# A change to a kernel

A Trainium2 kernel in Tile. Each change is traced through the code before it is run; then its result is given, and at the end why.

## The inputs

The reference program's inputs, by name, type and shape:

~~~text
x: float32 [128, 128, 128, 1]
L0_tok_w1: float32 [8, 8, 1, 64]
L0_tok_g1: float32 [64]
L0_tok_b1: float32 [64]
L0_tok_m1: float32 [64]
L0_tok_v1: float32 [64]
L0_tok_w2: float32 [4, 4, 64, 256]
L0_tok_g2: float32 [256]
L0_tok_b2: float32 [256]
L0_tok_m2: float32 [256]
L0_tok_v2: float32 [256]
L0_attn_Wq: float32 [256, 256]
L0_attn_Wk: float32 [256, 256]
L0_attn_Wv: float32 [256, 256]
L0_attn_w_mlp: float32 [32]
L0_attn_b_mlp: float32 [1]
L0_ffn_norm_w: float32 [256]
L0_ffn_router_w: float32 [4, 256]
L0_ffn_router_b: float32 [4]
L0_ffn_qkv_w: float32 [4, 192, 64]
L0_ffn_proj_w: float32 [4, 64, 64]
L0_ffn_proj_b: float32 [4, 64]
L0_ffn_out_w: float32 [256, 256]
L1_attn_Wq: float32 [256, 256]
L1_attn_bq: float32 [256]
L1_attn_Wk: float32 [256, 256]
L1_attn_bk: float32 [256]
L1_attn_Wv: float32 [256, 256]
L1_attn_bv: float32 [256]
L1_ffn_gate_w: float32 [256, 8]
L1_ffn_gate_b: float32 [8]
L1_ffn_w1: float32 [8, 256, 1024]
L1_ffn_b1: float32 [8, 1024]
L1_ffn_w2: float32 [8, 1024, 256]
L1_ffn_b2: float32 [8, 256]
~~~

## The kernel

This version passes the check below. Parts that the changes do not touch are left out, as marked.

~~~python
from contextlib import ExitStack
import numpy as np
import concourse.bass as bass
import concourse.tile as tile
from concourse import mybir
from concourse.bass_types import dram_disjoint_views
from concourse.masks import make_identity
from concourse._compat import with_exitstack
F32 = mybir.dt.float32
I32 = mybir.dt.int32
AF = mybir.ActivationFunctionType
ALU = mybir.AluOpType
AX = mybir.AxisListType
PSUM = bass.MemoryType.PSUM
DRAM = bass.MemoryType.DRAM
P = 128
B = 128
T = 64
D = 256
LN_EPS = 1e-5
BN_EPS = 1e-3
E, CAP, F = 8, 1280, 1024
class Ctx:
    def __init__(self, tc, const):
        nc = tc.nc
        self.tc, self.nc = tc, nc
        self.gf = const.tile([P, T], F32, name="gf")
        self.sidx = const.tile([P, T], I32, name="sidx")
        self.gidx = const.tile([P, T], I32, name="gidx")
        self.ident = const.tile([P, P], F32, name="ident")
        make_identity(nc, self.ident)
        self.nhalf = const.tile([P, T], F32, name="nhalf")
        nc.vector.memset(self.nhalf, -0.5)
    def buffers(self, big):
        self.x0 = big.tile([P, B * T], F32, name="x0")
        self.x1 = big.tile([P, B * T], F32, name="x1")
    def halves(self, order):
        return [x.rearrange("p (t b) -> p t b", b=B) for x in (self.x0, self.x1)]
def bcast(ap, axis, n):
    v = ap.unsqueeze(axis)
    shape = list(v.shape)
    shape[axis] = n
    return v.to_broadcast(shape)
def ln_stats(c, pool, src, n, tag):
    nc = c.nc
    mv = pool.tile([P, n, 2], F32, tag=f"mv{tag}", name=f"mv{tag}")
    rs = pool.tile([P, n], F32, tag=f"rs{tag}", name=f"rs{tag}")
    st = pool.tile([P, n, 6], F32, tag=f"st{tag}", name=f"st{tag}")
    for i in range(n):
        nc.vector.bn_stats(st[:, i, :], src[:, i, :])
    for i in range(n):
        nc.vector.bn_aggr(mv[:, i, :], st[:, i, :])
    nc.vector.tensor_scalar_add(rs, mv[:, :, 1], LN_EPS)
    nc.gpsimd.tensor_tensor(rs, rs, c.nhalf[:, :n], ALU.pow)
    return mv, rs
def ln_chunk(c, pool, src, n, dst, tag):
    mv, rs = ln_stats(c, pool, src, n, tag)
    for i in range(n):
        c.nc.vector.tensor_scalar(
            dst[:, i, :], src[:, i, :], mv[:, i, 0:1], rs[:, i : i + 1], ALU.subtract, ALU.mult
        )
def transpose_chunk(c, psum, xn, t0, n, order):
    nc = c.nc
    dst = c.halves(order)
    for fc in range(2):
        for i0 in range(0, n, 4):
            pt = psum.tile([P, 4, B], F32, tag="pt", name="pt")
            for i in range(4):
                nc.tensor.transpose(pt[:, i, :], xn[:, i0 + i, fc * P : (fc + 1) * P], c.ident)
            nc.scalar.copy(dst[fc][:, t0 + i0 : t0 + i0 + 4, :], pt)
def tokenizer(c, x, w1, bn1, w2, bn2):
    tc, nc, h2 = c.tc, c.nc, c.h2
    with (
        tc.tile_pool(name="tw", bufs=1) as wp,
        tc.tile_pool(name="tx", bufs=3) as xp,
        tc.tile_pool(name="ta", bufs=6) as ap_,
        tc.tile_pool(name="tp1", bufs=3, space=PSUM) as ps1,
        tc.tile_pool(name="tp2", bufs=4, space=PSUM) as ps2,
    ):
        w1bd = wp.tile([P, P], F32, name="w1bd")
        nc.gpsimd.memset(w1bd, 0.0)
        bnv1 = wp.tile([P, 4], F32, name="bnv1")
        bnv2 = wp.tile([P, 4, 4], F32, name="bnv2")
# ... lines 84 to 86 left out
        w2s = wp.tile([P, 8, D], F32, name="w2s")
# ... lines 88 to 91 left out
        def scale_offset(bnv, shape, name):
            s = wp.tile(shape, F32, name=f"s{name}")
            o = wp.tile(shape, F32, name=f"o{name}")
            nc.vector.tensor_scalar_add(s, bnv(3), BN_EPS)
            nc.gpsimd.tensor_tensor(s, s, c.nhalf[:, 0 : shape[1]], ALU.pow)
            nc.vector.tensor_mul(s, s, bnv(0))
            nc.vector.tensor_mul(o, bnv(2), s)
            nc.vector.tensor_sub(o, bnv(1), o)
            return s, o
        s1, o1 = scale_offset(lambda i: bnv1[:, i : i + 1], [P, 1], "1")
        s2, o2 = scale_offset(lambda i: bnv2[:, i, :], [P, 4], "2")
        inner, outer = {}, {}
        def conv1(ph):
            xt = xp.tile([P, 8, B], F32, tag="xt", name="xt")
            nc.sync.dma_start(xt, x[ph])
            a = ap_.tile([P, 8, B], F32, tag="a", name="a")
            d = ap_.tile([P, 8, B], F32, tag="d", name="d")
            for hf in range(2):
                pa = ps1.tile([P, 4, B], F32, tag="pa", name="pa")
                nc.tensor.matmul(pa, w1bd, xt[:, hf * 4 : hf * 4 + 4, :], start=True, stop=True)
                nc.scalar.activation(
                    a[:, hf * 4 : hf * 4 + 4, :], pa, AF.Identity, bias=o1, scale=s1
                )
            nc.gpsimd.memset(d[0:64, 0, :], 0.0)
            nc.gpsimd.memset(d[64:128, 7, :], 0.0)
            nc.vector.tensor_copy(d[0:64, 1:8, :], a[64:128, 0:7, :])
            nc.vector.tensor_copy(d[64:128, 0:7, :], a[0:64, 1:8, :])
            inner[ph], outer[ph] = a, d
        def conv2(oh):
            rows = [(kh, 2 * oh - 1 + kh) for kh in range(4) if 0 <= 2 * oh - 1 + kh < 16]
            taps = [(k * 4 + kh, src[ph]) for kh, ph in rows for k, src in ((0, inner), (1, outer))]
            for ab in range(4):
                pc = ps2.tile([P, 8, B // 2], F32, tag="pc", name="pc")
                for n, (k, src) in enumerate(taps):
                    for par in range(2):
                        r = slice(par * 64, par * 64 + 64)
                        nc.tensor.matmul(
                            pc[r],
                            w2s[:, k, ab * 64 : ab * 64 + 64],
                            src[:, :, r],
# ... lines 132 to 134 left out
                f = ab // 2 * 128 + oh * 16 + ab % 2 * 8
                o, i = h2[:, :, f : f + 8], pc.rearrange("p w n -> p n w")
                if ab % 2:
                    nc.vector.tensor_scalar(
                        o, i, s2[:, ab : ab + 1], o2[:, ab : ab + 1], ALU.mult, ALU.add
                    )
                else:
                    nc.scalar.activation(
                        o, i, AF.Identity, bias=o2[:, ab : ab + 1], scale=s2[:, ab : ab + 1]
                    )
        for ph in range(16):
            conv1(ph)
            if ph >= 2 and ph % 2 == 0:
                conv2(ph // 2 - 1)
        conv2(7)
def relu_attention(c, wqkv, wmlp, bmlp):
    tc, nc, h2 = c.tc, c.nc, c.h2
    NB = 16
    NP = NB // 2
    with (
        tc.tile_pool(name="aw", bufs=1) as wp,
        tc.tile_pool(name="an", bufs=2) as np_,
        tc.tile_pool(name="ab", bufs=2) as bp,
        tc.tile_pool(name="aat", bufs=1) as atp,
        tc.tile_pool(name="amv", bufs=3) as mvp,
        tc.tile_pool(name="amg", bufs=5) as mgp,
        tc.tile_pool(name="ae", bufs=3) as ep,
        tc.tile_pool(name="aps", bufs=2, space=PSUM) as pss,
        tc.tile_pool(name="apc", bufs=2, space=PSUM) as psc,
        tc.tile_pool(name="apq", bufs=3, space=PSUM) as psq,
        tc.tile_pool(name="apt", bufs=1, space=PSUM) as pst,
    ):
        w = wp.tile([P, 2, 3 * D], F32, name="w")
        nc.sync.dma_start(w, wqkv.rearrange("(c p) n -> p c n", p=P))
        wide = wp.tile([P, 2, 56], F32, name="wide")
        nc.gpsimd.memset(wide, 0.0)
        for g in range(8):
            nc.sync.dma_start(wide[g % 4 * 32 : g % 4 * 32 + 32, g // 4, 24 + g : 25 + g], wmlp)
        bm = wp.tile([P, 1], F32, name="bm")
        nc.sync.dma_start(bm, bmlp.partition_broadcast(P))
        def summed(dst, i, hf, part, start, stop):
            j, s = i % 4 * 32, 24 - i // 4 * 8
            nc.tensor.matmul(
                dst[j : j + 32], wide[:, hf, s : s + 32], part, start=start, stop=stop
            )
        def direct(i, hf):
            return i // 4 == 2 or (i // 4 == 3 and (hf == 0 or i % 4 == 2))
        def prepare(b0, blk):
            p0 = b0 // 2
            blk.xT = xT = bp.tile([P, 2, NP, P], F32, tag="xT", name="xT")
            blk.k = k = bp.tile([P, 2, NB, T], F32, tag="k", name="k")
            blk.v = v = bp.tile([P, NP, D], F32, tag="v", name="v")
            mv, rs = ln_stats(c, np_, h2[:, p0 : p0 + NP, :], NP, "a")
            nb = np_.tile([P, NP], F32, tag="nb", name="nb")
            nc.vector.scalar_tensor_tensor(nb, mv[:, :, 0], -1.0, rs, ALU.mult, ALU.mult)
            yield
            for n0 in range(0, NP, 2):
                xn = np_.tile([P, 2, D], F32, tag="xn", name="xn")
# ... lines 193 to 197 left out
                pt = psq.tile([P, 2, 2, P], F32, tag="pq", name="pt")
                for fc in range(2):
                    for n in range(2):
                        nc.tensor.transpose(pt[:, fc, n], xn[:, n, fc * P : fc * P + P], c.ident)
                nc.scalar.copy(xT[:, :, n0 : n0 + 2], pt)
                if n0 == 2:
                    yield
            yield
            for s in range(0, NP, 4):
                for fo in range(2):
                    pq = psq.tile([P, 8, T], F32, tag="pq", name="pk")
                    for fi in range(2):
                        nc.tensor.matmul(
                            pq.rearrange("p i t -> p (i t)"),
                            w[:, fi, D + fo * P : D + (fo + 1) * P],
                            xT[:, fi, s : s + 4, :].rearrange("p n t -> p (n t)"),
                            start=(fi == 0),
                            stop=(fi == 1),
                        )
                    nc.scalar.copy(k[:, fo, 2 * s : 2 * s + 8], pq)
                yield
            for i in range(0, NP, 2):
                pv = psq.tile([P, 2, D], F32, tag="pq", name="pv")
                for j in range(2):
                    for fi in range(2):
# ... lines 223 to 228 left out
                        )
                nc.scalar.copy(v[:, i : i + 2], pv)
                if i == 2:
                    yield
            pk = psq.tile([P, T], F32, tag="pq", name="pkb")
            for i0 in range(0, NB, 4):
                for hf in range(2):
                    for i in range(i0, i0 + 4):
                        js = [(n, f) for n in range(i % 4, NB, 4) for f in range(2)]
                        js = [(n, f) for n, f in js if not direct(n // 2 * 2, f)]
                        if (i, hf) in js:
                            summed(pk, i, hf, k[:, hf, i], (i, hf) == js[0], (i, hf) == js[-1])
            blk.kb = kb = bp.tile([P, T], F32, tag="kb", name="kb")
            nc.vector.tensor_scalar(kb, pk, -1.0, bm, ALU.mult, ALU.add)
            yield
        def scores(blk, q0):
            pq = psc.tile([P, 2, NB, 8], F32, tag="pc", name="pc")
            xi = blk.xT.rearrange("p c n (b t) -> p c (n b) t", b=2)
            for fo in range(2):
                for fi in range(2):
                    nc.tensor.matmul(
                        pq[:, fo],
                        w[:, fi, fo * P : (fo + 1) * P],
                        xi[:, fi, :, q0 : q0 + 8],
                        start=(fi == 0),
                        stop=(fi == 1),
                    )
            q = ep.tile([P, 2, NB // 2, 8], F32, tag="q", name="q")
            nc.scalar.copy(q, pq[:, :, NB // 2 :])
            blk.sc[q0] = sc = pss.tile([P, 8, T], F32, tag="sc", name="sc")
            nc.tensor.matmul(sc, c.ident, bcast(blk.kb, 1, 8), start=True, stop=False)
            def larger(pool, i, n, hf):
                m = pool.tile([P, n, 8, T], F32, tag="m", name="m")
                nc.vector.tensor_tensor(
                    m, bcast(pq[:, hf, i : i + n], 3, T), bcast(blk.k[:, hf, i : i + n], 2, 8), ALU.max
                )
                return m
            def difference(i, hf):
                m = mgp.tile([P, 2, 8, T], F32, tag="m", name="m")
                s = i - NB // 2
                nc.gpsimd.tensor_tensor(
                    m, bcast(q[:, hf, s : s + 2], 3, T), bcast(blk.k[:, hf, i : i + 2], 2, 8), ALU.subtract
                )
                nc.scalar.activation(m, m, AF.Relu)
                return m
            for n, (i0, hf) in enumerate(((0, 0), (8, 0), (0, 1), (4, 0), (8, 1), (4, 1), (12, 0), (12, 1))):
                if not direct(i0, hf) and not direct(i0 + 2, hf):
                    m = larger(mvp, i0, 4, hf)
                    parts = [m[:, j] for j in range(4)]
                else:
                    ms = [
                        difference(i, hf) if direct(i, hf) else larger(mgp, i, 2, hf)
                        for i in (i0, i0 + 2)
                    ]
                    parts = [m[:, j] for m in ms for j in range(2)]
                for j in range(4):
                    summed(sc, i0 + j, hf, parts[j], False, n == 7)
                yield
        def tail(blk, q0):
            sc = blk.sc.pop(q0)
            e = ep.tile([P, 8, T], F32, tag="e", name="e")
            mx = ep.tile([P, 8], F32, tag="mx", name="mx")
            nc.vector.tensor_reduce(mx, sc, AX.X, ALU.max)
            nc.vector.tensor_scalar_max(mx, mx, 0.0)
            nc.vector.scalar_tensor_tensor(e, sc, 0.0, bcast(mx, 2, T), ALU.max, ALU.subtract)
            nc.scalar.activation(e, e, AF.Exp)
            yield
            nc.vector.tensor_reduce(mx, e, AX.X, ALU.add)
            nc.vector.reciprocal(mx, mx)
            nc.gpsimd.tensor_mul(e, e, bcast(mx, 2, T))
            yield
            pt = pst.tile([P, 8, 64], F32, tag="pt", name="pt")
            rows = c.ident.rearrange("p (a b r) -> p b a r", b=2, r=32)
            for j in range(8):
                for par in range(2):
                    nc.tensor.matmul(
                        pt[par * 64 : par * 64 + 64, j], e[:, j], rows[:, par], start=True, stop=True
                    )
            if q0 == 0:
                blk.at = atp.tile([P, T, 64], F32, tag="at", name="at")
            nc.scalar.copy(blk.at[:, q0 : q0 + 8], pt)
            yield
        def finish(b0, blk):
            p0 = b0 // 2
            for hf in range(2):
                oT = np_.tile([P, NP, 2, T], F32, tag="oT", name="oT", bufs=1)
                po = [psq.tile([P, NP, T], F32, tag="pq", name="po") for _ in range(2)]
                for n in range(NP):
                    for g in range(4):
                        for par in range(2):
                            r = slice(par * 64, par * 64 + 64)
                            f = (hf * 4 + g) * 32
                            nc.tensor.matmul(
                                po[par][g * 32 : g * 32 + 32, n],
                                blk.v[r, n, f : f + 32],
                                blk.at[r, :, n % 2 * 32 + n // 2 * 8 + hf * 4 + g],
                                start=True,
                                stop=True,
                            )
                for par in range(2):
                    nc.scalar.copy(oT[:, :, par], po[par])
                for n0 in range(0, NP, 4):
                    pt = psq.tile([P, 4, P], F32, tag="pq", name="pto")
                    for n in range(4):
                        nc.tensor.transpose(
                            pt[:, n], oT[:, n0 + n].rearrange("p b t -> p (b t)"), c.ident
                        )
                    hv = h2[:, p0 + n0 : p0 + n0 + 4].rearrange("p n (d g) -> p n g d", g=8)
                    hv = hv[:, :, hf * 4 : hf * 4 + 4]
                    nc.vector.tensor_add(hv, hv, pt.rearrange("p n (g d) -> p n g d", d=32))
                yield
        class Block:
            def __init__(self):
                self.sc = {}
        def run(steps):
            for _ in steps:
                pass
        blocks = {0: Block()}
        run(prepare(0, blocks[0]))
        after, ending = iter(()), iter(())
        for b0 in range(0, B, NB):
            blk = blocks[b0]
            nxt = iter(())
            if b0 + NB < B:
                blocks[b0 + NB] = Block()
                nxt = prepare(b0 + NB, blocks[b0 + NB])
            for q0 in range(0, T, 8):
                for n, _ in enumerate(scores(blk, q0)):
                    if n in (1, 3, 5):
                        next(after, None)
                    if n in (6, 7):
                        next(ending, None)
                    if n == 6 and q0 > 0:
                        next(nxt, None)
                run(after)
                after = tail(blk, q0)
                if q0 == 0:
                    run(ending)
            run(nxt)
            ending = finish(b0, blk)
        run(after)
        run(ending)
def expert_attention(c, hd, normw, wr, br, wqkv, wproj, bproj, wout):
    tc, nc, h2 = c.tc, c.nc, c.h2
    SCALE = float(1.0 / np.sqrt(np.float32(32)))
    NP = B // 2
    with tc.tile_pool(name="fw", bufs=1) as wp:
        nw = wp.tile([P, 2], F32, name="nw")
        nc.sync.dma_start(nw, normw)
        wrs = wp.tile([P, 2, 4], F32, name="wrs")
        nc.sync.dma_start(wrs, wr.rearrange("(c p) e -> p c e", p=P))
        brs = wp.tile([P, 4], F32, name="brs")
        nc.sync.dma_start(brs, br.partition_broadcast(P))
        w = wp.tile([P, 3 * D], F32, name="w")
        for k in range(2):
            nc.sync.dma_start(w[k * 64 : k * 64 + 64, :], wqkv)
        wp_s = wp.tile([P, 2, 64], F32, name="wp_s")
        nc.scalar.dma_start(wp_s, wproj.rearrange("(c p) o -> p c o", p=P))
        bp = wp.tile([P, 64], F32, name="bp")
        nc.gpsimd.memset(bp, 0.0)
        nc.scalar.dma_start(bp[0:4, :], bproj)
        wo = wp.tile([P, 2, D], F32, name="wo")
        nc.scalar.dma_start(wo, wout.rearrange("(c p) n -> p c n", p=P))
        with (
            tc.tile_pool(name="fv", bufs=1) as vp,
            tc.tile_pool(name="fq", bufs=2) as qp,
            tc.tile_pool(name="fe", bufs=3) as ep,
            tc.tile_pool(name="fn", bufs=2) as np_,
            tc.tile_pool(name="fb", bufs=2) as bp_,
            tc.tile_pool(name="fps", bufs=4, space=PSUM) as pss,
            tc.tile_pool(name="fpy", bufs=2, space=PSUM) as psy,
            tc.tile_pool(name="fpq", bufs=2, space=PSUM) as psq,
        ):
            vbs, gTs = [], []
            for k in range(2):
                vb = vp.tile([P, 2, 4, 4, 2, 33], F32, name=f"vb{k}")
                nc.gpsimd.memset(vb, 0.0)
                for eh in range(2):
                    nc.gpsimd.memset(vb[eh * 64 : eh * 64 + 64, :, :, :, eh, 32:33], 1.0)
                vbs.append(vb)
                gT = vp.tile([P, P], F32, name=f"gT{k}")
                nc.gpsimd.memset(gT, 0.0)
                gTs.append(gT)
            NB = 8
            def prepare(p0):
                xT = bp_.tile([P, 2, NB, P], F32, tag="xT", name="xT")
                gate = bp_.tile([P, NB, 4], F32, tag="gate", name="gate")
                hc = h2[:, p0 : p0 + NB, :]
                x = np_.tile([P, NB, D], F32, tag="x", name="x")
                ln_chunk(c, np_, hc, NB, x, "a")
                nc.gpsimd.tensor_add(hc, hc, x)
                ln_chunk(c, np_, x, NB, x, "b")
                for n0 in range(0, NB, 4):
                    for fc in range(2):
                        pt = psq.tile([P, 4, P], F32, tag="pq", name="ptx")
                        for n in range(4):
                            nc.tensor.transpose(pt[:, n], x[:, n0 + n, fc * P : fc * P + P], c.ident)
                        nc.scalar.activation(
                            xT[:, fc, n0 : n0 + 4], pt, AF.Copy, scale=nw[:, fc : fc + 1]
                        )
                pg = psy.tile([P, NB, 4], F32, tag="py", name="pg")
                for n in range(NB):
                    for fc in range(2):
                        nc.tensor.matmul(
                            pg[:, n, :], xT[:, fc, n], wrs[:, fc, :], start=(fc == 0), stop=(fc == 1)
                        )
                gm = np_.tile([P, NB], F32, tag="gm", name="gm")
                nc.vector.tensor_add(gate, pg, bcast(brs, 1, NB))
                nc.vector.tensor_reduce(gm, gate, AX.X, ALU.max)
                nc.vector.tensor_sub(gate, gate, bcast(gm, 2, 4))
                nc.scalar.activation(gate, gate, AF.Exp)
                nc.vector.tensor_reduce(gm, gate, AX.X, ALU.add)
                nc.vector.reciprocal(gm, gm)
                nc.vector.tensor_mul(gate, gate, bcast(gm, 2, 4))
                return xT, gate
            blocks = {0: prepare(0)}
            for p in range(NP):
                vb, gT = vbs[p % 2], gTs[p % 2]
                if p % NB == 4 and p + 4 < NP:
                    blocks[p + 4] = prepare(p + 4)
                xT, gate = blocks[p // NB * NB]
                pn = p % NB
                qk = qp.tile([P, 4, 2, 2, P], F32, tag="qk", name="qk")
                for cq in range(4):
                    r = slice(cq % 2 * 64, cq % 2 * 64 + 64)
                    pq = psq.tile([P, 2, 2, P], F32, tag="pq", name="pq")
                    for k in range(2):
                        for eh in range(2):
                            nc.tensor.matmul(
                                pq[:, k, eh, :],
                                w[r, k * D + eh * P : k * D + eh * P + P],
                                xT[r, cq // 2, pn],
                                start=True,
                                stop=True,
                            )
                    nc.scalar.copy(qk[:, cq], pq)
                for par in range(2):
                    r = slice(par * 64, par * 64 + 64)
                    pv = psq.tile([P, 2, 2, P], F32, tag="pq", name="pv")
                    for j in range(2):
                        for cc in range(2):
                            for eh in range(2):
                                nc.tensor.matmul(
                                    pv[eh * 64 : eh * 64 + 64, j, cc, :],
                                    xT[r, cc, pn, j * 64 : j * 64 + 64],
                                    w[r, 2 * D + eh * P : 2 * D + eh * P + P],
                                    start=True,
                                    stop=True,
                                )
                    for j in range(2):
                        for eh in range(2):
                            e_ = slice(eh * 64, eh * 64 + 64)
                            nc.any.tensor_copy(
                                vb[e_, j, par::2, :, eh, 0:32],
                                pv[e_, j].rearrange("p c (r d) -> p c r d", d=32),
                            )
                scs = [pss.tile([P, 4, 2, T], F32, tag="sc", name="sc") for _ in range(4)]
                for cq in range(4):
                    for eh in range(2):
                        for j in range(2):
                            for r in range(4):
                                rr = slice(r * 32, r * 32 + 32)
                                nc.tensor.matmul(
                                    scs[r][j * 64 : j * 64 + 64, cq, eh, :],
                                    qk[rr, cq, 0, eh, j * 64 : j * 64 + 64],
                                    qk[rr, cq, 1, eh, j * 64 : j * 64 + 64],
                                    start=True,
                                    stop=True,
                                )
                y = ep.tile([P, 4, 2, 4, 32], F32, tag="y", name="y", bufs=2)
                for r in range(4):
                    sc = scs[r]
                    e = ep.tile([P, 8, T], F32, tag="e", name="e")
                    mx = ep.tile([P, 8], F32, tag="mx", name="mx")
                    scv = sc.rearrange("p c e s -> p (c e) s")
                    nc.vector.tensor_reduce(mx, scv, AX.X, ALU.max)
                    nc.vector.tensor_sub(e, scv, bcast(mx, 2, T))
                    nc.scalar.activation(e, e, AF.Exp, scale=SCALE)
                    pt = psq.tile([P, 4, P], F32, tag="pq", name="pt")
                    for cq in range(4):
                        nc.tensor.transpose(
                            pt[:, cq, :],
                            e[:, 2 * cq : 2 * cq + 2, :].rearrange("p e s -> p (e s)"),
                            c.ident,
                        )
                    et = ep.tile([P, 4, P], F32, tag="et", name="et")
                    nc.scalar.copy(et, pt)
                    py = psy.tile([P, 4, 2, 33], F32, tag="py", name="py")
                    for cq in range(4):
                        for j in range(2):
                            nc.tensor.matmul(
                                py[j * 64 : j * 64 + 64, cq].rearrange("p e d -> p (e d)"),
                                et[:, cq, j * 64 : j * 64 + 64],
                                vb[:, j, cq, r].rearrange("p e d -> p (e d)"),
                                start=True,
                                stop=True,
                            )
                    f = ep.tile([P, 4, 2], F32, tag="f", name="f")
                    nc.vector.reciprocal(f, py[:, :, :, 32])
                    nc.vector.tensor_mul(f, f, bcast(gate[:, pn, r // 2 :: 2], 1, 4))
                    nc.vector.tensor_mul(y[:, :, :, r, :], py[:, :, :, 0:32], bcast(f, 3, 32))
                pgt = psy.tile([4, P], F32, tag="py", name="pgt")
                nc.tensor.transpose(pgt, gate[:, pn, :], c.ident)
                nc.any.tensor_copy(gT[0:4, :], pgt)
                yT = ep.tile([P, 4, 2, P], F32, tag="yT", name="yT", bufs=2)
                for c0 in range(0, 4, 2):
                    pt = psq.tile([P, 2, 2, P], F32, tag="pq", name="pty")
                    for cq in range(2):
                        for eh in range(2):
                            nc.tensor.transpose(
                                pt[:, cq, eh, :],
                                y[:, c0 + cq, eh].rearrange("p r d -> p (r d)"),
                                c.ident,
                            )
                    nc.any.tensor_copy(yT[:, c0 : c0 + 2], pt)
                po = psy.tile([P, 2, P], F32, tag="py", name="po")
                for cq in range(4):
                    o = po[cq % 2 * 64 : cq % 2 * 64 + 64, cq // 2, :]
                    for eh in range(2):
                        nc.tensor.matmul(o, wp_s[:, eh, :], yT[:, cq, eh, :], start=(eh == 0), stop=False)
                    nc.tensor.matmul(o, bp, gT, start=False, stop=True)
                oT = ep.tile([P, 2, P], F32, tag="oT", name="oT", bufs=2)
                nc.any.tensor_copy(oT, po)
                pw = psy.tile([P, D], F32, tag="py", name="pw")
# ... lines 553 to 560 left out
def linear_attention(c, hd, wqkv, bqkv):
    tc, nc, h = c.tc, c.nc, c.h
    with (
        tc.tile_pool(name="ln", bufs=2) as np_,
        tc.tile_pool(name="lnp", bufs=4, space=PSUM) as npp,
    ):
        for t0 in range(0, T, 8):
            (nc.sync if t0 % 16 else nc.scalar).dma_start(h[:, t0 : t0 + 8, :], hd[:, t0 : t0 + 8, :])
            xn = np_.tile([P, 8, D], F32, tag="xn", name="xn")
# ... lines 570 to 572 left out
    with (
        tc.tile_pool(name="lw", bufs=1) as wp,
        tc.tile_pool(name="ls", bufs=1) as sp,
        tc.tile_pool(name="lpq", bufs=2, space=PSUM) as psq,
        tc.tile_pool(name="lpv", bufs=2, space=PSUM) as psv,
        tc.tile_pool(name="lps", bufs=1, space=PSUM) as pss,
        tc.tile_pool(name="lpo", bufs=2, space=PSUM) as pso,
    ):
        w = wp.tile([P, 2, 3 * D], F32, name="w")
        nc.sync.dma_start(w, wqkv.rearrange("(c p) n -> p c n", p=P))
        bs = wp.tile([P, 3 * D], F32, name="bs")
        nc.scalar.dma_start(bs, bqkv.partition_broadcast(P))
        ones = wp.tile([P, P], F32, name="ones")
        nc.gpsimd.memset(ones, 1.0)
        am = wp.tile([P, P], F32, name="am")
        nc.gpsimd.memset(am, 0.0)
        for hp in range(4):
            q = wp.tile([P, 16, D], F32, tag="q", name="q")
            k = wp.tile([P, 16, D], F32, tag="k", name="k")
            v = wp.tile([P, 16, D], F32, tag="v", name="v")
            for i in range(0, 16, 2):
                pv = psv.tile([P, 2, D], F32, tag="pv", name="pv")
                for j in range(2):
                    t = hp * 16 + i + j
                    pq = psq.tile([P, 2 * D], F32, tag="pq", name="pq")
# ... lines 598 to 613 left out
            st = sp.tile([P, P], F32, tag="st", name="st")
            mc = sp.tile([P, 1], F32, tag="mc", name="mc")
            dg = sp.tile([P, P], F32, tag="dg", name="dg")
            nc.vector.tensor_reduce(st, q3, AX.X, ALU.max)
            pm = pss.tile([P, P], F32, tag="pm", name="pm")
# ... lines 619 to 621 left out
            pb = pss.tile([P, P], F32, tag="pm", name="pb")
# ... lines 623 to 626 left out
            pr = pss.tile([P, P], F32, tag="pm", name="pr")
            nc.tensor.matmul(pr, ones, st, start=True, stop=True)
            rq = sp.tile([P, P], F32, tag="rq", name="rq")
# ... lines 630 to 633 left out
            ks = sp.tile([P, 2, 32], F32, tag="ks", name="ks")
# ... lines 635 to 646 left out
            pa = pss.tile([P, P], F32, tag="pa", name="pa")
# ... lines 648 to 652 left out
            vT = sp.tile([P, 32, B], F32, tag="vT", name="vT")
            for d0 in range(0, 32, 4):
                pt = psq.tile([P, 4, B], F32, tag="pq", name="pt")
# ... lines 656 to 658 left out
            for d0 in range(0, 32, 4):
                po = pso.tile([P, 4, 2, T], F32, tag="po", name="po")
# ... lines 661 to 666 left out
def zero_rows(c, zp, buf):
    nc = c.nc
    z = zp.tile([P, 512], F32, name="z")
    nc.gpsimd.memset(z, 0.0)
    zr = buf[0 : E * CAP, :].rearrange("(p n r) f -> p n (r f)", p=P, r=2)
    for n in range(0, 40, 4):
        nc.sync.dma_start(zr[:, n : n + 4, :], bcast(z, 1, 4))
def route(c, buf, wg, bg):
    tc, nc, h = c.tc, c.nc, c.h
    gf, sidx, gidx = c.gf, c.sidx, c.gidx
    with tc.tile_pool(name="mr", bufs=1) as rp:
        bgs = rp.tile([P, E], F32, name="bgs")
        nc.sync.dma_start(bgs, bg.partition_broadcast(P))
        wgs = rp.tile([P, 2, E], F32, name="wgs")
        nc.sync.dma_start(wgs, wg.rearrange("(c p) e -> p c e", p=P))
        xn = [x.rearrange("p (t f) -> p t f", f=D) for x in (c.x0, c.x1)]
        with (
            tc.tile_pool(name="mn", bufs=2) as np_,
            tc.tile_pool(name="mg", bufs=1) as gp,
            tc.tile_pool(name="mnp", bufs=3, space=PSUM) as npp,
            tc.tile_pool(name="mgp", bufs=1, space=PSUM) as gpp,
        ):
            pl = gpp.tile([P, T, E], F32, name="pl")
            for t0 in range(0, T, 8):
                xc = xn[t0 // 32][:, t0 % 32 : t0 % 32 + 8, :]
                ln_chunk(c, np_, h[:, t0 : t0 + 8, :], 8, xc, "a")
                for i in range(0, 8, 2):
                    pt = npp.tile([P, 2, 2, B], F32, tag="pt", name="pt")
# ... lines 695 to 699 left out
                    xt = np_.tile([P, 2, 2, B], F32, tag="xt", name="xt")
# ... lines 701 to 710 left out
            def g8(name):
                return gp.tile([P, T, E], F32, name=name)
            def g1(name):
                return gp.tile([P, T], F32, name=name)
# ... lines 715 to 736 left out
            before = gp.tile([P, P], F32, name="before")
# ... lines 738 to 741 left out
            pp = gpp.tile([P, E], F32, name="pp")
# ... lines 743 to 768 left out
def experts(c, buf, ybuf, w1, b1, w2, b2):
    tc, nc = c.tc, c.nc
    NT = 5
    with (
        tc.tile_pool(name="ew", bufs=2) as wp,
        tc.tile_pool(name="ex", bufs=2) as xp,
        tc.tile_pool(name="ept", bufs=2, space=PSUM) as pst,
        tc.tile_pool(name="eph", bufs=2, space=PSUM) as psh,
        tc.tile_pool(name="epo", bufs=2, space=PSUM) as pso,
    ):
        for e in range(E):
            w1s = wp.tile([P, 2, F], F32, tag="w1", name="w1s")
            nc.sync.dma_start(w1s, w1[e].rearrange("(c p) f -> p c f", p=P))
            w2s = wp.tile([P, 8, D], F32, tag="w2", name="w2s")
            nc.scalar.dma_start(w2s, w2[e].rearrange("(c p) f -> p c f", p=P))
            b1s = wp.tile([P, 8], F32, tag="b1", name="b1s")
            nc.sync.dma_start(b1s, b1[e])
            b2s = wp.tile([P, D], F32, tag="b2", name="b2s")
            nc.scalar.dma_start(b2s, b2[e].partition_broadcast(P))
            for hf in range(2):
                r0 = e * CAP + hf * NT * P
                xr = xp.tile([P, NT, D], F32, tag="xr", name="xr")
# ... lines 791 to 793 left out
                xt = xp.tile([P, 2, NT, P], F32, tag="xt", name="xt")
                for n in range(NT):
                    pt = pst.tile([P, 2, P], F32, tag="pt", name="pt")
# ... lines 797 to 799 left out
                hT = xp.tile([P, 8, 2, NT * 64], F32, tag="hT", name="hT")
                for f in range(8):
                    ph = psh.tile([P, 2, 512], F32, tag="ph", name="ph")
# ... lines 803 to 816 left out
                yr = xp.tile([P, NT, D], F32, tag="yr", name="yr")
                for n in range(NT):
                    po = pso.tile([P, D], F32, tag="po", name="po")
# ... lines 820 to 831 left out
def collect(c, ybuf, out):
    tc, nc, h = c.tc, c.nc, c.h
    gf, gidx = c.gf, c.gidx
    NG = 8
    with tc.tile_pool(name="o", bufs=3) as op:
        for t0 in range(0, T, NG):
            y = op.tile([P, NG, D], F32, tag="y", name="y")
# ... lines 839 to 849 left out
            nf = op.tile([P, NG, D], I32, tag="nf", name="nf")
            a = op.tile([P, NG, D], F32, tag="a", name="a")
            b = op.tile([P, NG, D], F32, tag="b", name="b")
# ... lines 853 to 860 left out
def vit_tower(ctx: ExitStack, tc: tile.TileContext, a, out):
    const = ctx.enter_context(tc.tile_pool(name="const", bufs=1))
    dram = ctx.enter_context(tc.tile_pool(name="dram", bufs=1, space=DRAM))
    c = Ctx(tc, const)
    buf = dram.tile([E * CAP + B * T, D], F32, name="buf")
    ybuf = dram.tile([E * CAP, D], F32, name="ybuf")
    hd = dram.tile([B, T, D], F32, name="hd")
    with tc.tile_pool(name="stream", bufs=1) as sp:
        c.h2 = sp.tile([P, B // 2, D], F32, name="h2")
        tokenizer(c, a["x"], a["w1"], a["bn1"], a["w2"], a["bn2"])
        relu_attention(c, a["wqkv0"], a["wmlp"], a["bmlp"])
        with tc.tile_pool(name="z", bufs=1) as zp:
# ... lines 873 to 876 left out
    with tc.tile_pool(name="h", bufs=1) as hp:
        c.h = hp.tile([P, T, D], F32, name="h")
        with tc.tile_pool(name="big", bufs=1) as big:
# ... lines 880 to 912 left out
def kernel(**inputs):
# ... lines 914 to 917 left out
    aps = {
        k: nc.dram_tensor(f"in_{k}", v.shape, mybir.dt.from_np(v.dtype), kind="ExternalInput").ap()
        for k, v in arrays.items()
    }
    out = nc.dram_tensor("out", (B, T, D), F32, kind="ExternalOutput").ap()
# ... lines 923 to 927 left out
~~~

## The check

Each version is built for the chip and then run in the instruction-level simulator with its race detector on. The run must end, and the outputs must be finite and agree with the reference within bounds. A version can fail by a data race, a semaphore race, a deadlock, NaN or inf, wrong values, a read of memory that it has not written, or a refusal by the build. The simulator fills memory that was never written with NaN and refuses most reads of bytes that still belong to an earlier tile. Tile gives a tile its slot at its first write; tiles of one tag take their slots in the order in which the code first writes them, while other ready work may be reordered; a deadlock over slots is found when the kernel is built.

## Change 1, to the kernel above

~~~diff
--- before.py
+++ after.py
@@ -241,8 +241,9 @@
             blk.kb = kb = bp.tile([P, T], F32, tag="kb", name="kb")
             nc.vector.tensor_scalar(kb, pk, -1.0, bm, ALU.mult, ALU.add)
             yield
-        def scores(blk, q0):
-            pq = psc.tile([P, 2, NB, 8], F32, tag="pc", name="pc")
+        def queries(blk, q0):
+            blk.pq[q0] = pc = psc.tile([P, 2 * NB * 8 + 8], F32, tag="pc", name="pc")
+            pq = pc[:, : 2 * NB * 8].rearrange("p (c i t) -> p c i t", c=2, i=NB)
             xi = blk.xT.rearrange("p c n (b t) -> p c (n b) t", b=2)
             for fo in range(2):
                 for fi in range(2):
@@ -253,61 +254,60 @@
                         start=(fi == 0),
                         stop=(fi == 1),
                     )
-            q = ep.tile([P, 2, NB // 2, 8], F32, tag="q", name="q")
+            blk.q[q0] = q = ep.tile([P, 2, NB // 2, 8], F32, tag="q", name="q")
             nc.scalar.copy(q, pq[:, :, NB // 2 :])
-            blk.sc[q0] = sc = pss.tile([P, 8, T], F32, tag="sc", name="sc")
-            nc.tensor.matmul(sc, c.ident, bcast(blk.kb, 1, 8), start=True, stop=False)
-            def larger(pool, i, n, hf):
+        class Chunk:
+            def __init__(self, blk, q0):
+                self.blk, self.q0, self.parts = blk, q0, {}
+                self.pc = blk.pq.pop(q0)
+                self.pq = self.pc[:, : 2 * NB * 8].rearrange("p (c i t) -> p c i t", c=2, i=NB)
+                self.q = blk.q.pop(q0)
+                self.sc = pss.tile([P, 8, T], F32, tag="sc", name="sc")
+                nc.tensor.matmul(self.sc, c.ident, bcast(blk.kb, 1, 8), start=True, stop=False)
+            def larger(self, pool, i, n, hf):
                 m = pool.tile([P, n, 8, T], F32, tag="m", name="m")
-                nc.vector.tensor_tensor(
-                    m, bcast(pq[:, hf, i : i + n], 3, T), bcast(blk.k[:, hf, i : i + n], 2, 8), ALU.max
-                )
-                return m
-            def difference(i, hf):
+                k = bcast(self.blk.k[:, hf, i : i + n], 2, 8)
+                nc.vector.tensor_tensor(m, bcast(self.pq[:, hf, i : i + n], 3, T), k, ALU.max)
+                for j in range(n):
+                    self.parts[i + j, hf] = m[:, j]
+            def difference(self, i, hf):
                 m = mgp.tile([P, 2, 8, T], F32, tag="m", name="m")
                 s = i - NB // 2
-                nc.gpsimd.tensor_tensor(
-                    m, bcast(q[:, hf, s : s + 2], 3, T), bcast(blk.k[:, hf, i : i + 2], 2, 8), ALU.subtract
+                k = bcast(self.blk.k[:, hf, i : i + 2], 2, 8)
+                nc.gpsimd.tensor_tensor(m, bcast(self.q[:, hf, s : s + 2], 3, T), k, ALU.subtract)
+                nc.scalar.activation(m, m, AF.Relu)
+                for j in range(2):
+                    self.parts[i + j, hf] = m[:, j]
+            def add(self, i0, hf, last=False):
+                for i in range(i0, i0 + 4):
+                    summed(self.sc, i, hf, self.parts[i, hf], False, last)
+            def exponents(self):
+                self.e = e = ep.tile([P, 8, T], F32, tag="e", name="e")
+                self.mx = mx = ep.tile([P, 8], F32, tag="mx", name="mx")
+                pm = self.pc[:, 2 * NB * 8 :]
+                nc.vector.tensor_reduce(pm, self.sc, AX.X, ALU.max)
+                nc.vector.tensor_scalar_max(mx, pm, 0.0)
+                nc.vector.scalar_tensor_tensor(
+                    e, self.sc, 0.0, bcast(mx, 2, T), ALU.max, ALU.subtract
                 )
-                nc.scalar.activation(m, m, AF.Relu)
-                return m
-            for n, (i0, hf) in enumerate(((0, 0), (8, 0), (0, 1), (4, 0), (8, 1), (4, 1), (12, 0), (12, 1))):
-                if not direct(i0, hf) and not direct(i0 + 2, hf):
-                    m = larger(mvp, i0, 4, hf)
-                    parts = [m[:, j] for j in range(4)]
-                else:
-                    ms = [
-                        difference(i, hf) if direct(i, hf) else larger(mgp, i, 2, hf)
-                        for i in (i0, i0 + 2)
-                    ]
-                    parts = [m[:, j] for m in ms for j in range(2)]
-                for j in range(4):
-                    summed(sc, i0 + j, hf, parts[j], False, n == 7)
-                yield
-        def tail(blk, q0):
-            sc = blk.sc.pop(q0)
-            e = ep.tile([P, 8, T], F32, tag="e", name="e")
-            mx = ep.tile([P, 8], F32, tag="mx", name="mx")
-            nc.vector.tensor_reduce(mx, sc, AX.X, ALU.max)
-            nc.vector.tensor_scalar_max(mx, mx, 0.0)
-            nc.vector.scalar_tensor_tensor(e, sc, 0.0, bcast(mx, 2, T), ALU.max, ALU.subtract)
-            nc.scalar.activation(e, e, AF.Exp)
-            yield
-            nc.vector.tensor_reduce(mx, e, AX.X, ALU.add)
-            nc.vector.reciprocal(mx, mx)
-            nc.gpsimd.tensor_mul(e, e, bcast(mx, 2, T))
-            yield
-            pt = pst.tile([P, 8, 64], F32, tag="pt", name="pt")
-            rows = c.ident.rearrange("p (a b r) -> p b a r", b=2, r=32)
-            for j in range(8):
-                for par in range(2):
-                    nc.tensor.matmul(
-                        pt[par * 64 : par * 64 + 64, j], e[:, j], rows[:, par], start=True, stop=True
-                    )
-            if q0 == 0:
-                blk.at = atp.tile([P, T, 64], F32, tag="at", name="at")
-            nc.scalar.copy(blk.at[:, q0 : q0 + 8], pt)
-            yield
+                nc.scalar.activation(e, e, AF.Exp)
+            def sums(self):
+                nc.vector.tensor_reduce(self.mx, self.e, AX.X, ALU.add)
+                nc.vector.reciprocal(self.mx, self.mx)
+            def weights(self):
+                nc.gpsimd.tensor_mul(self.e, self.e, bcast(self.mx, 2, T))
+            def transposed(self):
+                blk, q0 = self.blk, self.q0
+                pt = pst.tile([P, 8, 64], F32, tag="pt", name="pt")
+                rows = c.ident.rearrange("p (a b r) -> p b a r", b=2, r=32)
+                for j in range(8):
+                    for par in range(2):
+                        nc.tensor.matmul(
+                            pt[par * 64 : par * 64 + 64, j], self.e[:, j], rows[:, par], start=True, stop=True
+                        )
+                if q0 == 0:
+                    blk.at = atp.tile([P, 64, T], F32, tag="at", name="at")
+                nc.scalar.copy(blk.at[:, :, q0 : q0 + 8], pt.rearrange("p q c -> p c q"))
         def finish(b0, blk):
             p0 = b0 // 2
             for hf in range(2):
@@ -321,12 +321,13 @@
                             nc.tensor.matmul(
                                 po[par][g * 32 : g * 32 + 32, n],
                                 blk.v[r, n, f : f + 32],
-                                blk.at[r, :, n % 2 * 32 + n // 2 * 8 + hf * 4 + g],
+                                blk.at[r, n % 2 * 32 + n // 2 * 8 + hf * 4 + g, :],
                                 start=True,
                                 stop=True,
                             )
                 for par in range(2):
                     nc.scalar.copy(oT[:, :, par], po[par])
+                yield
                 for n0 in range(0, NP, 4):
                     pt = psq.tile([P, 4, P], F32, tag="pq", name="pto")
                     for n in range(4):
@@ -336,38 +337,71 @@
                     hv = h2[:, p0 + n0 : p0 + n0 + 4].rearrange("p n (d g) -> p n g d", g=8)
                     hv = hv[:, :, hf * 4 : hf * 4 + 4]
                     nc.vector.tensor_add(hv, hv, pt.rearrange("p n (g d) -> p n g d", d=32))
-                yield
         class Block:
             def __init__(self):
-                self.sc = {}
+                self.pq, self.q = {}, {}
         def run(steps):
             for _ in steps:
                 pass
+        chunks = [(b0, q0) for b0 in range(0, B, NB) for q0 in range(0, T, 8)]
         blocks = {0: Block()}
         run(prepare(0, blocks[0]))
-        after, ending = iter(()), iter(())
-        for b0 in range(0, B, NB):
-            blk = blocks[b0]
-            nxt = iter(())
-            if b0 + NB < B:
-                blocks[b0 + NB] = Block()
-                nxt = prepare(b0 + NB, blocks[b0 + NB])
-            for q0 in range(0, T, 8):
-                for n, _ in enumerate(scores(blk, q0)):
-                    if n in (1, 3, 5):
-                        next(after, None)
-                    if n in (6, 7):
-                        next(ending, None)
-                    if n == 6 and q0 > 0:
-                        next(nxt, None)
-                run(after)
-                after = tail(blk, q0)
-                if q0 == 0:
-                    run(ending)
-            run(nxt)
-            ending = finish(b0, blk)
-        run(after)
-        run(ending)
+        with tc.manual_schedule():
+            queries(blocks[0], 0)
+            before, others = None, []
+            for n, (b0, q0) in enumerate(chunks):
+                blk = blocks[b0]
+                if q0 == 8 and b0 + NB < B:
+                    blocks[b0 + NB] = Block()
+                    others.append(prepare(b0 + NB, blocks[b0 + NB]))
+                def other():
+                    if others and next(others[0], others) is others:
+                        others.pop(0)
+                ch = Chunk(blk, q0)
+                ch.difference(8, 0)
+                ch.larger(mvp, 0, 4, 0)
+                ch.add(0, 0)
+                if before:
+                    before.exponents()
+                ch.difference(10, 0)
+                ch.add(8, 0)
+                ch.larger(mvp, 4, 4, 0)
+                ch.add(4, 0)
+                if n + 1 < len(chunks):
+                    b1, q1 = chunks[n + 1]
+                    if b1 != b0:
+                        while others:
+                            other()
+                    queries(blocks[b1], q1)
+                ch.difference(8, 1)
+                if before:
+                    before.sums()
+                other()
+                ch.difference(10, 1)
+                ch.larger(mvp, 0, 4, 1)
+                ch.add(8, 1)
+                ch.add(0, 1)
+                if before:
+                    before.weights()
+                ch.difference(12, 0)
+                if before:
+                    before.transposed()
+                    if q0 == 0:
+                        others.append(finish(chunks[n - 1][0], before.blk))
+                ch.larger(mvp, 4, 4, 1)
+                ch.add(4, 1)
+                ch.difference(14, 0)
+                ch.larger(mgp, 12, 2, 1)
+                ch.add(12, 0)
+                ch.difference(14, 1)
+                other()
+                ch.add(12, 1, True)
+                before = ch
+            before.exponents()
+            before.sums()
+            before.weights()
+            before.transposed()
+            run(finish(b0, blk))
 def expert_attention(c, hd, normw, wr, br, wqkv, wproj, bproj, wout):
     tc, nc, h2 = c.tc, c.nc, c.h2
     SCALE = float(1.0 / np.sqrt(np.float32(32)))
~~~

### Trace

1. The hunks in order.
   - `scores` becomes `queries`: `pc` grows from 256 to 264 fp32, is stored in `blk.pq[q0]`, and `q` goes to `blk.q[q0]`.
   - The new class `Chunk` holds `sc` (pool `aps`), `larger` (`amv`/`amg`), `difference` (`amg`), `add`, and the softmax as `exponents`, `sums`, `weights`, `transposed`. The row maximum goes into `pc` columns 256 to 263.
   - `at` turns from `[P, T, 64]` into `[P, 64, T]`, both at the write and in `finish`.
   - `finish` yields after the `oT` copies, not after the adds.
   - `Block` holds dicts `pq` and `q`. The driver is one loop over 64 chunks inside `tc.manual_schedule()`, with a work list `others`.

2. Shape and bank of `pc`. `2 * NB * 8 + 8` = 264 fp32 = 1056 bytes, inside one 2 KiB bank. `pc[:, :256]` splits with c=2, i=16 into t=8. `pq[:, fo]` is `[P, 16, 8]`, matching `xi[:, fi, :, q0 : q0 + 8]`. PSUM pools take 2+2+3+1 = 8 banks, as before. Nothing overflows.

3. Is the maximum in PSUM legal? `nc.vector.tensor_reduce(pm, self.sc, AX.X, ALU.max)` has one PSUM input and a 4-byte PSUM output; the Trainium skill's PSUM page allows VectorE one PSUM tensor input and 4-byte writes. `tensor_scalar_max(mx, pm, 0.0)` reads the eight columns just written. The `scalar_tensor_tensor` takes `sc` from PSUM and `mx` from SBUF, again one PSUM tensor. The later sum goes into `mx` in SBUF, so GpSimd's `tensor_mul(self.e, self.e, ...)` and `difference` (which reads `self.q`) touch no PSUM.

4. Can `queries` disturb `pm` or `pq` of a live chunk? `apc` has 2 slots. In chunk n, `pc(n)` and `pc(n-1)` are live at the start. `before.exponents()` contains the last use of `pc(n-1)`; `queries` for n+1 comes after it and takes that slot. For n=0, `pc(0)` and `pc(1)` fill the two slots. For n=63 no query is issued. The start flag clears bits for the whole bank, but the two `fo` groups run one after the other and `pm` is engine data. The order closes it.

5. `sc` in `aps`, 2 slots: `sc(n)` is first written in the constructor while `sc(n-1)` waits for `exponents`; `sc(n+1)` comes after that. At most two are live, and `pss` suffices even in strict program order.

6. Sum contents. The bias matmul is `start=True` over the whole bank. Adds follow in order (0,0), (8,0), (4,0), (8,1), (0,1), (4,1), (12,0), (12,1): all eight groups once, with stop on the last over i=12..15, which covers j=0, 32, 64, 96. Does the choice between maximum and Relu still match `direct`? `direct` holds for i=8 and 10 in both halves, 12 and 14 in half 0, and 14 in half 1. The code calls `difference` on exactly those and `larger(mgp, 12, 2, 1)` on the remaining pair. `kb` leaves out the same set. Each `parts[i, hf]` key is written before its `add`: (4..7, 1) by `larger(mvp, 4, 4, 1)`, and (14, 15, 1) by `difference(14, 1)` just ahead of the last add. Values agree.

7. Slots for `m`. In `amg` (5): two live at `add(8, 0)`, two at `add(8, 1)`; then diff(12,0), diff(14,0) and larger(12,1) make three, `add(12, 0)` frees two, and diff(14,1) makes two. In `amv` (3) one is live at a time. In `ae` (3), `q(n)` and `q(n+1)` overlap, while `e` lives from `exponents` to `transposed` and `mx` from `exponents` to `weights` in one chunk. No write has to wait for a later reader.

8. The single slot of `at` is the tight place. `at(b)` is first written by `transposed` of q0=0, which runs during chunk q0=8 of block b. Have all reads of `at(b-1)` been issued by then? `finish(b-1)` is appended in chunk q0=0 after `before.transposed()` of q0=56. The second `other()` of that chunk runs its step 1: half 0 matmuls and copies, then the yield. At q0=8 `prepare` is appended behind it, so `others[0]` is still `finish`. The first `other()` there runs step 2: half 0 transposes and adds, then half 1 matmuls with the last reads of `at(b-1)`. That call stands after `before.sums()` and ahead of `before.transposed()`. So the old `at` is fully read first, by one call's margin, and no slot cycle arises.

9. `at` layout. `pt` is `[P, 8, 64]`; rearranged to p c q it is `[P, 64, 8]`, equal to `blk.at[:, :, q0 : q0 + 8]`. `finish` reads `blk.at[r, idx, :]`, the same element as the old `[r, :, idx]`. The largest index is 32+24+4+3 = 63. The byte count stays at 16 KiB per partition.

10. `oT`, one slot, is now live across a yield. Step 2 finishes the half 0 transposes before the half 1 copies write it; step 3 reads half 1. `prepare` does not use tag `oT`. The two `po` tiles are allocated and drained in one step, so `psq` with 3 slots holds no tile over a yield in `finish`. In `prepare`, each `psq` tile in printed code is also copied before the next yield, `pkb` included. Some `prepare` lines are left out (the normalised `xn` and the `pv` matmuls); they are unchanged.

11. Work list counts. `prepare` has yields after the statistics, at n0=2, after the transposes, two for `s`, one at i=2, and one final: 7, so 8 calls exhaust it. Block 0: from q0=8, two calls per chunk, done at q0=32. Middle block: `finish` needs 3 calls (one at q0=0, two at q0=8), then `prepare` runs over q0=16 to 40. At q0=56 `while others: other()` empties anything left before `queries(blocks[b1], q1)`. The sentinel test `is others` pops only on exhaustion, since generators yield None. Block 112 appends no `prepare`, and its `finish(96)` ends at q0=8.

12. `ab` pool, 2 slots. Does `prepare(b+1)` overwrite something of b-1 still to be read? `xT(b-1)` was last read by the query issued in q0=48 and `k(b-1)`/`kb(b-1)` in q0=56, both past. `v(b-1)` is last read in `finish` step 2, at q0=8, ahead of any `prepare` step in that block. `h2` slices of the two generators are different blocks.

13. End. After the loop `before` is chunk 63, `b0` is 112 and `blk` its block; the four stages and `finish` run and write its `h2`. At n=0 every `before` use is guarded. Popped keys `blk.pq.pop(q0)` were each set by `queries` one chunk earlier, including (0, 0) ahead of the loop.

14. `tc.manual_schedule()` is new. If it holds program order, steps 4, 5, 7, 8, 10 and 12 show the slots that they examine freed by earlier instructions; cross-engine accesses of a bank stay tracked by tile. Engine waits then point only backwards, so no cycle is formed.

15. Weighing. No fault was found. The riskiest access is the first write of the single `at` slot in `transposed` at q0=8; it is closed by the first `other()` of that chunk, which runs the last reads of the previous `at`. Next is `pm` inside `pc`, closed by `queries` standing after `before.exponents()`. The remaining doubt is the manual scheduling mode itself. The forecast is a pass.

Verdict before the run: it passes the check (chance of passing: 86 in 100).

### Result

The version passed the check.

## Why change 1 passed

A near version deadlocked:

~~~text
DeadlockException: Deadlock detected!
Tile at_2216 (needed by I-2217, InstTensorCopy from kernel.py::310) is waiting for a slot of tag 'at' (without tag= or offset=, a tile's tag is its name) of pool 'aat' (bufs=1); all of that tag's slots are held by at_1245.
Tile m_2346 (needed by I-2347, InstTensorTensor from kernel.py::277) is waiting for a slot of tag 'm' (without tag= or offset=, a tile's tag is its name) of pool 'amg' (bufs=5); all of that tag's slots are held by m_2224, m_2227, m_2233, m_2311, m_2326.
If the tiles on a line above must be live at the same time, raise bufs= for their tag or give some of them another tag.
  line 959, in kernel: with tile.TileContext(nc) as tc:
~~~

From that version to this one:

~~~diff
--- before.py
+++ after.py
@@ -338,6 +338,4 @@
                     hv = hv[:, :, hf * 4 : hf * 4 + 4]
                     nc.vector.tensor_add(hv, hv, pt.rearrange("p n (g d) -> p n g d", d=32))
-                if hf == 0:
-                    yield
         class Block:
             def __init__(self):
~~~

The tightest place is the one slot of pool `aat`. `transposed` of q0=0 first writes the new `at` in chunk q0=8, so the last reads of the previous block's `at`, the half 1 matmuls in `finish`, must not stand behind work that waits for that write.

`finish` is appended in chunk q0=0 and gets one call there, from the second `other()`. The next call is the first `other()` of q0=8, just after `before.sums()`. With only `yield` after the `oT` copies, that call runs the half 0 adds and goes on into the half 1 matmuls, ahead of `before.transposed()`.

The near version also had `if hf == 0:` / `yield` after the adds. Its second call stopped there, and the half 1 matmuls moved to the second `other()` of q0=8, behind the new `at` write. The message shows this: `at_2216`, needed by an InstTensorCopy, waits while `at_1245` holds the only slot. The `m` line of `amg` is likely a consequence: later Relu work and adds cannot advance past the stuck copy, so all five slots stay held.

The deciding rule, from the stated slot behaviour and the message: the readers that free a single slot must precede the next tile's first write where order is kept and they would otherwise stand behind work that waits for that write.

The trace in hindsight. The forecast was right. Step 8 decided it: it counted the calls of `finish` and found the old `at` fully read "by one call's margin", which is exactly the margin that the near version's extra `yield` used up. Step 14 rested on a guess that `tc.manual_schedule()` holds program order; the near version's deadlock fits that, and the pass settles that the slots suffice under it. Step 10 rested partly on left-out lines of `prepare`, and the build's acceptance settles its slot doubt. How the eight-column maximum in `pc` behaves on a chip was not run.

To carry over. When a generator's yields or its call points are moved under a kept program order, count the calls and check that the last reader of each single-slot tile is issued before the next tile of that tag is first written.
